# A change to a kernel

A Trainium2 kernel in Tile. Each change is traced through the code before it is run; then its result is given, and at the end why.

## The inputs

From the reference program:

~~~python
kernel_name = 'mk_sandwich_d1_jaxref_r4_25b501'
~~~

The reference program's inputs, by name, type and shape:

~~~text
L0_attn_hidden_states: float32 [16, 512, 256]
L0_attn_Wq: float32 [256, 256]
L0_attn_bq: float32 [256]
L0_attn_Wk: float32 [256, 256]
L0_attn_bk: float32 [256]
L0_attn_Wv: float32 [256, 256]
L0_attn_bv: float32 [256]
L0_ffn_ln_gamma: float32 [256]
L0_ffn_ln_beta: float32 [256]
L0_ffn_abel_w: float32 [256, 256]
L0_ffn_abel_b: float32 [256]
L0_ffn_moe_gate_w: float32 [256, 8]
L0_ffn_moe_gate_b: float32 [8]
L0_ffn_ew1: float32 [8, 256, 512]
L0_ffn_eb1: float32 [8, 512]
L0_ffn_ew2: float32 [8, 512, 256]
L0_ffn_eb2: float32 [8, 256]
L0_ffn_gens: float32 [3, 256, 256]
L0_ffn_gc_w: float32 [512, 1]
L0_ffn_gc_b: float32 [1]
~~~

## The kernel

This version passes the check below. Parts that the changes do not touch are left out, as marked.

~~~python
import math
from contextlib import ExitStack
import concourse.bass as bass
import concourse.tile as tile
from concourse import bass_isa, mybir
from concourse._compat import with_exitstack
from concourse.masks import make_identity
F32 = mybir.dt.float32
I32 = mybir.dt.int32
BF16 = mybir.dt.bfloat16
AF = mybir.ActivationFunctionType
ALU = mybir.AluOpType
AX = mybir.AxisListType
PSUM = bass.MemoryType.PSUM
P = 128
B, S, D = 16, 512, 256
H, HD, BLK = 16, 16, 64
NG = H // 4
E, HID = 8, 512
G = 256
PAGES = 2 * B * S // G + E - 1
ROW = D + 3
NOWHERE = 1 << 20
W = D + 1
NROT = 3
EPS = 1e-5
TAYLOR = 15
HALVINGS = 2
MOST_NORM = 8.0
MOST_HALVINGS = 100
BIG = 2.0**96
FAR = 2.0**80
ORDER = [1, 2, 0, 7, 3, 4, 5, 6]
MEET = [[(0, 320)], [(0, 512)], [(64, 448)], [(128, 256), (320, 512)]]
MET = [sum(hi - lo for lo, hi in runs) for runs in MEET]
PACKS = [
# ... lines 37 to 40 left out
BESIDE = ["pcpcc", "rpcceed", "ppcPpd", "rcpd", "cpcd", "cpPddd", "Pccrdd", "PccPcdd"]
BESIDE_BEFORE_LAST = [*BESIDE[:-1], "cccddc"]
BESIDE_LAST = ["eedcccc", "rcddc", "rc", "cccd", "ccccdddd", "rddcdd", "cr", ""]
LAST = "cllllrclrclrlrwwwwwwlllcwwllllcclwwwwllwlllcccccc" + 19 * "w" + 8 * "l"
EARLY_TURNS = 31
MOST = 68
KNOWN = 32
RUNS = [(0, 0, 1, 2), (1, 0, 0, 1), (1, 64, 7, 1), (2, 0, 3, 2), (3, 0, 5, 2)]
@with_exitstack
def kernel_body(ctx: ExitStack, tc: tile.TileContext, a: dict, out: bass.AP):
    nc = tc.nc
    x = a["x"]
    ENG = mybir.EngineType
    keep = ctx.enter_context(tc.tile_pool(name="keep", bufs=1))
    ident = keep.tile([P, P], F32, name="ident")
    make_identity(nc, ident)
    halves = keep.tile([P, 2, 4], F32, name="halves")
# ... lines 58 to 60 left out
    rot = keep.tile([P, 2, W], F32, name="rot")
    left = keep.tile([P, 1], I32, name="left")
    opened = keep.tile([P, 1], I32, name="opened")
    small_rows = keep.tile([P, NROT, 3, 2], F32, name="small_rows")
    sums = keep.tile([P, B * 4, H], F32, name="sums")
    spread = keep.tile([P, B, 2, 4], F32, name="spread")
    power = keep.tile([P, B, 2, 4], F32, name="power")
    above = keep.tile([P, B, 4], F32, name="above")
    whose = [
        keep.tile([1, n], I32, name=f"whose{i}")
        for i, n in enumerate((KNOWN, MOST - KNOWN, PAGES - MOST))
    ]
    gamma, beta = (keep.tile([P, 2], F32, name=n) for n in ("gamma", "beta"))
    gcw = [keep.tile([P, D], F32, name=f"gcw{i}") for i in range(2)]
    gcb = keep.tile([P, 1], F32, name="gcb")
    def constants():
        nc.sync.dma_start(gamma, a["gamma"])
        nc.sync.dma_start(beta, a["beta"])
        for i in range(2):
            nc.sync.dma_start(gcw[i], a["gcw"][i * D : (i + 1) * D].partition_broadcast(P))
        nc.sync.dma_start(gcb, a["gcb"].partition_broadcast(P))
    dram = ctx.enter_context(tc.tile_pool(name="dram", bufs=1, space=bass.MemoryType.DRAM))
    slots_d = dram.tile([PAGES * G, ROW], F32, name="slots_d")
    made_d = dram.tile([2 * B * S, W], F32, name="made_d")
    x1_d = dram.tile([B, P, 4, D], F32, name="x1_d")
    lin_d = dram.tile([B, P, 4, D], F32, name="lin_d")
    eb2r_d = dram.tile([E, W], F32, name="eb2r_d")
    stored = {}
    def scattered(key, inst, behind=None):
        tc.declare_no_dep(inst.ins, group=key, reason="no row is stored twice, or once it is read")
        tc.add_to_no_dep_group(key, inst.ins)
        stored.setdefault(key, []).append(inst.ins.name)
        if behind is not None:
            waits(inst, behind)
    def waits(inst, name):
        tc.add_manual_dep(
            inst.ins,
            name,
            mybir.DependencyInfo(mybir.DependencyClass.Sync, mybir.DependencyReason.DATA),
            reason="reads or overwrites what that stored",
        )
    def gathered(key, inst, until=None):
        for name in stored[key][:until]:
            waits(inst, name)
        tc.add_to_no_dep_group(key, inst.ins)
    def asked(slots, i):
        lo, hi = ((0, KNOWN), (KNOWN, MOST), (MOST, PAGES))[i]
        first = slots_d.bitcast(I32).rearrange("(n g) c -> n g c", g=G)[lo:hi, 0, D + 2]
        gathered(slots, nc.sync.dma_start(whose[i], first.unsqueeze(0)))
    def place(b, t, store=False, part=slice(0, 4), queues=(nc.sync,)):
        for c, p0, blk, n in RUNS:
            if not part.start <= c < part.stop:
                continue
            here = t[p0 : p0 + n * BLK, c, :]
            there = (out if store else x)[b, blk * BLK : (blk + n) * BLK, :]
            queue = queues[c % len(queues)]
            queue.dma_start(*((there, here) if store else (here, there)))
    def generators(rp):
        ga = rp.tile([P, NROT, 2, D], F32, name="ga")
        nc.sync.dma_start(ga, a["gens"].rearrange("g (k p) c -> p g k c", p=P))
        gt = rp.tile([P, NROT, 2, D], F32, name="gt")
        nc.sync.dma_start(gt, a["gens_t"].rearrange("g (k p) c -> p g k c", p=P))
        eb2t = rp.tile([P, 2, E], F32, name="eb2t")
        nc.sync.dma_start(eb2t, a["eb2_t"].rearrange("(k p) e -> p k e", p=P))
        return ga, gt, eb2t
    def unit(rp):
        eye = rp.tile([P, 2, D], F32, name="eye")
        nc.gpsimd.memset(eye, 0.0)
        for k in range(2):
            nc.gpsimd.tensor_copy(eye[:, k, k * P : (k + 1) * P], ident)
        return eye
    def halvings(rp, ga):
        rows = rp.tile([P, NROT, 2], F32, name="rowsums")
        nc.vector.tensor_reduce(rows, ga, AX.X, ALU.add, apply_absolute_value=True)
        rowmax = rp.tile([P, NROT], F32, name="rowmax")
        nc.vector.tensor_reduce(rowmax, rows, AX.X, ALU.max)
        norm = rp.tile([P, NROT], F32, name="norm")
        nc.gpsimd.partition_all_reduce(norm, rowmax, P, bass_isa.ReduceOp.max)
        expo = rp.tile([P, NROT], I32, name="expo")
        nc.vector.tensor_scalar(
            expo, norm.bitcast(I32), 23, None, ALU.logical_shift_right
        )
        more = rp.tile([P, NROT], I32, name="more")
# ... lines 144 to 146 left out
    def product(ps, lhs_t, rhs):
        for m in range(2):
            for k in range(2):
                nc.tensor.matmul(
                    ps[:, m, :],
                    lhs_t[:, k, m * P : (m + 1) * P],
                    rhs[:, k, :],
                    start=k == 0,
                    stop=k == 1,
                )
    def turned(rps, tag, x):
        ps = rps.tile([P, 2, D], F32, tag=tag, name="flip")
        for k in range(2):
            for m in range(2):
                nc.tensor.transpose(
                    ps[:, m, k * P : (k + 1) * P], x[:, k, m * P : (m + 1) * P], ident
                )
        return ps
    def rotated(rp, rps, tag, eb2t, ps, copy=nc.vector.tensor_copy):
        copy(rot[:, :, 0:D], ps)
        for k in range(2):
            junk = rp.tile([P, D], F32, name="junk")
# ... lines 169 to 172 left out
        ps = rps.tile([E, W], F32, tag=tag, name="eb2ps")
        for k in range(2):
            nc.tensor.matmul(ps, eb2t[:, k, :], rot[:, k, :], start=k == 0, stop=k == 1)
        eb2r = rp.tile([E, W], F32, name="eb2r")
        nc.vector.tensor_copy(eb2r, ps)
        nc.sync.dma_start(eb2r_d, eb2r)
    def rotations(rp, rps, tag, got, late):
        ga, gt, eb2t = got
        a2, a3, a3t, y = (rp.tile([P, 2, D], F32, name=n) for n in ("a2", "a3", "a3t", "y"))
        coef = [1.0 / math.factorial(n) for n in range(TAYLOR + 1)]
        def copy(dst, ps):
            (nc.scalar.copy if late else nc.vector.tensor_copy)(dst, ps)
        def multiplied(lhs_t, rhs):
            ps = rps.tile([P, 2, D], F32, tag=tag, name="power")
            product(ps, lhs_t, rhs)
            return ps
        def third(dst, n, x):
            nc.vector.tensor_scalar(dst, x, coef[n + 1], None, ALU.mult)
            nc.vector.scalar_tensor_tensor(dst, a2, coef[n + 2], dst, ALU.mult, ALU.add)
            for k in range(2):
                own = dst[:, k, k * P : (k + 1) * P]
                nc.vector.scalar_tensor_tensor(own, ident, coef[n], own, ALU.mult, ALU.add)
        def tested(g, i, x, most):
            rows = small_rows[:, g, i, :]
            nc.vector.tensor_reduce(rows, x, AX.X, ALU.add, apply_absolute_value=True)
            nc.vector.tensor_scalar(rows, rows, most, None, ALU.is_le)
# ... lines 199 to 243 left out
    def any_rotations():
        with tc.tile_pool(name="rots", bufs=1) as rp, tc.tile_pool(
            name="rotps", bufs=2, space=PSUM
        ) as rps:
# ... lines 248 to 250 left out
            expo = rp.tile([P, NROT], I32, name="scale_e")
            nc.vector.tensor_scalar(expo, more, -1.0, 127.0 - HALVINGS, ALU.mult, ALU.add)
            scale = rp.tile([P, NROT], I32, name="scale")
            nc.vector.tensor_scalar(scale, expo, 23, None, ALU.logical_shift_left)
            scale = scale.bitcast(F32)
            xx = rp.tile([P, NROT, 2, D], F32, name="xx")
            xt = rp.tile([P, NROT, 2, D], F32, name="xt")
# ... lines 258 to 263 left out
            for n in range(TAYLOR - 1, 0, -1):
                for g in range(NROT):
                    ps = rps.tile([P, 2, D], F32, tag="a", name="horner")
# ... lines 267 to 272 left out
            def square(g):
                ps = rps.tile([P, 2, D], F32, tag="a", name="sq")
                product(ps, xt[:, g], xx[:, g])
                ps_t = rps.tile([P, 2, D], F32, tag="b", name="sq_t")
                product(ps_t, xx[:, g], xt[:, g])
                nc.vector.tensor_copy(xx[:, g], ps)
                nc.scalar.copy(xt[:, g], ps_t)
# ... lines 280 to 286 left out
            ps = rps.tile([P, 2, D], F32, tag="a", name="r12")
            product(ps, xt[:, 1], xx[:, 2])
            nc.vector.tensor_copy(xx[:, 1], ps)
            ps = rps.tile([P, 2, D], F32, tag="a", name="r012")
# ... lines 291 to 293 left out
    def norms(pool, src, n):
        mv = pool.tile([P, 4, 2], F32, tag="mv", name="mv")
        for c in range(n):
            moments(pool, mv, src(c), c)
        return mv, deviations(pool, mv, n)
    def moments(pool, mv, src, c):
        st = pool.tile([P, 6], F32, tag="st", name="st")
        nc.vector.bn_stats(st, src)
        nc.vector.bn_aggr(mv[:, c, :], st)
    def deviations(pool, mv, n):
        rs = pool.tile([P, 4], F32, tag="rs", name="rs")
        nc.vector.tensor_scalar(rs[:, :n], mv[:, :n, 1], EPS, None, ALU.add)
        nc.gpsimd.tensor_tensor(rs[:, :n], rs[:, :n], neghalf[:, :n], ALU.pow)
        return rs
    def normed(dst, src, mv, rs, c):
        nc.vector.tensor_scalar(
            dst, src, mv[:, c, 0:1], rs[:, c : c + 1], ALU.subtract, ALU.mult
        )
    def flipped(pool, src, k):
        ps = pool.tile([P, 4, P], F32, tag="m", name="flip")
        for c in range(4):
            nc.tensor.transpose(ps[:, c, :], src[:, c, k * P : (k + 1) * P], ident)
        return ps.rearrange("p c t -> p (c t)")
    def met(c):
        at = 0
        for lo, hi in MEET[c]:
            yield slice(lo, hi), slice(at, at + hi - lo)
            at += hi - lo
    def attention(lowered, slots, ffn):
        att = ctx.enter_context(ExitStack())
        one = att.enter_context(tc.tile_pool(name="one", bufs=1))
        small = att.enter_context(tc.tile_pool(name="small", bufs=6))
        xp = att.enter_context(tc.tile_pool(name="xp", bufs=4))
        rt = att.enter_context(tc.tile_pool(name="route", bufs=1))
        ps_m = att.enter_context(tc.tile_pool(name="ps_m", bufs=3, space=PSUM))
        early = ctx.enter_context(ExitStack())
        right = {"side": "right"}
        first = early.enter_context(tc.tile_pool(name="first", bufs=1, **right))
        qk = early.enter_context(tc.tile_pool(name="qk", bufs=6, **right))
        pp = early.enter_context(tc.tile_pool(name="probs", bufs=8, **right))
        ps_s = early.enter_context(tc.tile_pool(name="ps_s", bufs=2, space=PSUM, **right))
        ps_o = early.enter_context(tc.tile_pool(name="ps_o", bufs=1, space=PSUM, **right))
        added = [first.tile([P, NG, S], F32, name=f"added_{n}") for n in "qk"]
        def weight(name, cols):
            t = first.tile([P, 2, cols], F32, name=name)
            nc.scalar.dma_start(t, a[name].rearrange("(k p) c -> p k c", p=P))
            return t
        def const(name, shape, src, queue=nc.scalar):
            t = one.tile(shape, F32, name=name)
            queue.dma_start(t, src)
            return t
        xs = {}
        def load(b):
            xs[b] = xp.tile([P, 4, D], F32, name="x")
            place(b, xs[b])
        in_order = att.enter_context(ExitStack())
        in_order.enter_context(
            tc.manual_schedule(engines={ENG.PE, ENG.DVE, ENG.Activation, ENG.Pool})
        )
        load(0)
        wq, wk = weight("wq", D), weight("wk", D)
        bq, bk = const("bq", [P, NG], a["bq"]), const("bk", [P, NG], a["bk"])
        owns = const("owns", [P, 2], a["owns"])
        row = {}
        for name in ("row_q", "row_k"):
            row[name] = pp.tile([P, 2, S], F32, tag="p", name=name)
            nc.scalar.dma_start(row[name], a[name])
        wv = weight("wv", D)
        bv = const("bv", [P, D], a["bv"].partition_broadcast(P))
        warm = one.tile([P, 1], F32, name="warm")
        nc.scalar.activation(warm, ident[:, 0:1], AF.Exp)
        load(1)
        if not lowered:
            got = generators(one)
        load(2)
        wa = const("wa", [P, 2, D + E], a["wa"].rearrange("(k p) c -> p k c", p=P), nc.sync)
        ba = const("ba", [P, D + E], a["ba"].partition_broadcast(P), nc.sync)
        lower = const("lower", [P, 4, E * E], a["lower"], nc.sync)
        if not lowered:
            constants()
        vals = []
        for i in range(2):
            v = first.tile([P, 4, H, 32], F32, name=f"vals{i}")
            vals.append(v)
        def blank(v):
            nc.gpsimd.memset(v, 0.0)
            nc.gpsimd.memset(v[:, :, :, HD : HD + 1], 1.0)
        def add_rows():
            for t, name, bias in zip(added, ("row_q", "row_k"), (bq, bk)):
                for g in range(NG):
                    own = bias[:, g : g + 1]
                    less = (own, ALU.add, ALU.subtract)
                    if name == "row_q" or lowered:
                        less = (None, ALU.add)
                    nc.vector.tensor_scalar(t[:, g, :], row[name][:, g % 2, :], own, *less)
        tops = []
        for i in range(4 if lowered else 0):
            t = one.tile([P, 4, P], F32, name=f"tops{i}")
# ... lines 392 to 394 left out
        def project(b):
            mv = small.tile([P, 4, 2], F32, tag="mv", name="mv")
# ... lines 397 to 402 left out
            h = one.tile([P, 4, D], F32, name="h")
# ... lines 404 to 406 left out
            ht = one.tile([P, 2, S], F32, name="ht")
# ... lines 408 to 410 left out
            hk = one.tile([P, 2, S], F32, name="hk")
            def queries_or_keys(u, i):
                kept, w, src = ((qs, wq, ht), (ks, wk, hk))[i]
                ps = ps_m.tile([P, S], F32, tag="m", name="proj")
# ... lines 415 to 422 left out
                for odd in range(2):
                    g = 2 * u + odd
                    t = qk.tile([P, S], F32, tag="qk"[i], name="qk")
# ... lines 426 to 429 left out
            def values(c):
                ps = ps_m.tile([P, D], F32, tag="m", name="projv")
# ... lines 432 to 463 left out
        def largest(b, g):
            q, k = qs[b, g], ks[b, g]
            top = tops[(b * NG + g) % 4]
            for c in range(4):
                for two_heads in range(2):
                    ps = ps_s.tile([P, 2, S], F32, tag="s", name="score")
# ... lines 470 to 484 left out
        def scores(b, g, pack):
            q, k = qs[b, g], ks[b, g]
            ps = [ps_s.tile([P, 2, S], F32, tag="s", name="score") for _ in range(2)]
# ... lines 488 to 497 left out
            for i in range(2):
                pr = pp.tile([P, 2, S], F32, tag="p", name="prob")
# ... lines 500 to 502 left out
        def weigh(b, g, pack, got):
            first, last = pack is PACKS[0], pack is PACKS[-1]
            if first:
                pos[0] = ps_o.tile([P, S], F32, tag="o", name="att")
# ... lines 507 to 516 left out
            if last:
                if g == 0:
                    outs[b] = one.tile([P, NG, S], F32, tag="outs", name="outs", bufs=2)
                nc.scalar.copy(outs[b][:, g, :], po)
        pos = {}
        def close(b):
            o = outs.pop(b)
            ctxs = one.tile([P, 4, D], F32, tag="passing", name="ctxs")
            mv = small.tile([P, 4, 2], F32, tag="mv", name="mv")
            for c in range(4):
                ps = ps_m.tile([P, H, 32], F32, tag="m", name="back")
# ... lines 528 to 533 left out
                rec = (
                    small.tile([P, H], F32, name="rec") if lowered else sums[:, 4 * b + c, :]
# ... lines 536 to 548 left out
            mv1 = small.tile([P, 4, 2], F32, tag="mv", name="mv")
# ... lines 550 to 572 left out
            rows = one.tile([P, 2, 4, ROW], F32, name="rows", bufs=2)
# ... lines 574 to 578 left out
            xn = one.tile([P, 2, S], F32, tag="passing", name="xn")
# ... lines 580 to 588 left out
            lin = one.tile([P, 4, D + E], F32, name="lin")
            for c in range(4):
                ps = ps_m.tile([P, D + E], F32, tag="m", name="abel")
# ... lines 592 to 618 left out
        before = one.tile([P, 2, P], BF16, name="before")
# ... lines 620 to 623 left out
        number = one.tile([P, 2, 4, E], F32, name="number")
# ... lines 625 to 630 left out
        empty = one.tile([P, ROW], F32, name="empty")
        nc.gpsimd.memset(empty, 0.0)
        nc.gpsimd.memset(empty.bitcast(I32)[:, D : D + 1], NOWHERE)
        count = one.tile([P, 5, E], F32, name="count")
        nc.vector.memset(count[:, 4, :], 0.0)
        filled = one.tile([P, E], F32, name="filled")
        nc.vector.memset(filled, 0.0)
        behind = one.tile([P, E], F32, name="behind")
        nc.vector.memset(behind, 0.0)
        def route(b, lg, rows):
            big = [P, 4, E, E]
            over = rt.tile(big, F32, name="over")
            ties = rt.tile(big, F32, name="ties")
# ... lines 644 to 658 left out
            rank = rt.tile([P, 4, E], F32, name="rank")
            nc.vector.tensor_reduce(rank, over, AX.X, ALU.add)
            chosen = rt.tile([P, 2, 4, E], F32, name="chosen")
            for r in range(2):
                nc.vector.tensor_scalar(chosen[:, r], rank, float(r), None, ALU.is_equal)
            either = rt.tile([P, 4, E], BF16, name="either")
            nc.vector.tensor_scalar(either, rank, 2.0, None, ALU.is_lt)
            which = rt.tile([P, 2, 4, E], F32, name="which")
# ... lines 667 to 672 left out
            first = rt.tile([P, 4], F32, name="top")
            nc.vector.tensor_reduce(first, lg, AX.X, ALU.max)
            work = rt.tile([P, 2, 4, E], F32, name="work")
            nc.vector.tensor_tensor(work[:, 0], chosen[:, 1], lg, ALU.mult)
            apart = rt.tile([P, 4], F32, name="apart")
# ... lines 678 to 684 left out
            whom = rt.tile([P, 2, 4], F32, name="whom")
# ... lines 686 to 695 left out
            ps = ps_m.tile([P, 2, 4, E], F32, tag="m", name="places")
# ... lines 697 to 710 left out
            place_ = rt.tile([P, 4, E], F32, name="place_")
            nc.vector.tensor_tensor(place_, ps[:, 0], count[:, 0:4, :], ALU.add)
            whole = rt.tile([P, E], I32, name="whole")
# ... lines 714 to 717 left out
            now = rt.tile([P, E], F32, name="now")
            nc.vector.tensor_copy(now, whole)
            used = rt.tile([P, 1], F32, name="used")
            nc.vector.tensor_reduce(used, filled, AX.X, ALU.add)
            more = rt.tile([P, E], F32, name="more")
            nc.vector.tensor_tensor(more, now, filled, ALU.subtract)
            earlier = rt.tile([P, E, E], F32, name="earlier")
            nc.vector.tensor_tensor(
                earlier, under, more.unsqueeze(1).to_broadcast([P, E, E]), ALU.mult
            )
            yield
            ahead = rt.tile([P, E], F32, name="ahead")
            nc.vector.tensor_reduce(ahead, earlier, AX.X, ALU.add)
            nc.vector.scalar_tensor_tensor(
                ahead, ahead, used, filled, ALU.add, ALU.subtract
            )
            step = rt.tile([P, E], F32, name="step")
            nc.vector.scalar_tensor_tensor(
                step, ahead, float(G), behind, ALU.mult, ALU.subtract
            )
            edge = rt.tile([P, E], F32, name="edge")
            nc.vector.tensor_scalar(edge, filled, float(G), None, ALU.mult)
            wide = [P, 4, E]
            further = rt.tile(wide, F32, name="further")
# ... lines 742 to 755 left out
            slot = rt.tile([P, 2, 4], F32, name="slot")
            nc.vector.tensor_reduce(slot, work, AX.X, ALU.add)
            slot_i = rt.tile([P, 2, 4], I32, name="slot_i")
            nc.vector.tensor_copy(slot_i, slot)
            nc.vector.tensor_scalar(more, more, 0.0, None, ALU.is_gt)
            nc.vector.tensor_tensor(more, more, step, ALU.mult)
            nc.vector.tensor_tensor(behind, behind, more, ALU.add)
            nc.vector.tensor_copy(filled, now)
            if b == B - 1:
                nc.vector.tensor_reduce(used, filled, AX.X, ALU.add)
                nc.vector.tensor_copy(opened, used)
            return slot_i
        turns, taken, late = iter(()), 0, []
        if not lowered:
            turns = rotations(one, ps_m, "m", got, late)
        for v in vals:
            blank(v)
        ahead = project(0)
        for _ in range(3):
            next(ahead)
        add_rows()
        for _ in range(5):
            next(ahead)
        emptied = nc.sync.dma_start(
            slots_d.rearrange("(n p) c -> p n c", p=P),
            empty.unsqueeze(1).to_broadcast([P, PAGES * G // P, ROW]),
        ).ins.name
        if not lowered:
            nc.vector.tensor_scalar(gcb, gcb, 0.5, None, ALU.mult)
        packs = [(b, g, pack) for b in range(B) for g in range(NG) for pack in PACKS]
        ready = {}
        def prepare(n):
            if n < len(packs):
                b, g, pack = packs[n]
                if lowered and pack is PACKS[0]:
                    largest(b, g)
                ready[n] = scores(b, g, pack)
        none = iter(())
        beside = {"p": none, "P": project(1), "c": none, "d": none, "e": none, "r": turns}
        beside["p"] = ahead
        for n, pieces in enumerate(("ppppP", "pP", "pPPP")):
            prepare(n)
            for which in pieces:
                next(beside[which])
        for b in range(B):
            for rest in (beside["p"], beside["e"]):
                assert next(rest, None) is None
            beside["p"] = beside["P"]
            beside["P"] = project(b + 2) if b + 2 < B else none
            beside["e"] = beside["d"]
            beside["d"] = beside["c"]
            beside["c"] = close(b - 1) if b > 0 else none
            if 0 < b and b + 2 < B:
                load(b + 2)
            pieces = BESIDE
            if b + 2 >= B:
                pieces = BESIDE_LAST if b + 1 == B else BESIDE_BEFORE_LAST
            for g in range(NG):
                now = 3 * (b * NG + g)
                prepare(now + 3)
                for n in range(now, now + 3):
                    weigh(*packs[n], ready.pop(n))
                for half in range(2):
                    prepare(now + 4 + half)
                    for which in pieces[2 * g + half]:
                        if which == "r" and b + 1 < B:
                            if taken == EARLY_TURNS:
                                continue
                            taken += 1
                        next(beside[which], None)
                if b == KNOWN * G // (2 * S) + 2 and g == 0:
                    asked(slots, 0)
        for which in ("p", "d", "e"):
            assert next(beside[which], None) is None
        early.close()
        ready, beside["w"] = second_weights(ffn)
        beside["l"] = close(B - 1)
        late.append(True)
        for which in LAST:
            next(beside[which], None)
        for which in ("c", "l", "w", "r"):
            assert next(beside[which], None) is None
        in_order.close()
        att.close()
        return ready
    def second_weights(ffn):
        right = {"side": "right"}
        four = ffn.enter_context(tc.tile_pool(name="wfour", bufs=4, **right))
        one = ffn.enter_context(tc.tile_pool(name="wone", bufs=1, **right))
        ps_e = ffn.enter_context(tc.tile_pool(name="pw_e", bufs=4, space=PSUM, **right))
        w2t = {}
        def load(e):
            w2t[e] = four.tile([P, 2, HID], F32, tag="w2t", name="w2t")
            nc.sync.dma_start(w2t[e], a["ew2_t"][e].rearrange("(k p) c -> p k c", p=P))
        for e in range(4):
            load(e)
        w2 = one.tile([P, E, HID // P, W], F32, name="w2")
        eb2r = one.tile([P, E, W], F32, name="eb2r_b")
        def multiplied():
            for e in range(E):
                for m in range(HID // P):
                    ps = ps_e.tile([P, W], F32, tag="e", name="w2r")
                    for k in range(2):
                        nc.tensor.matmul(
                            ps,
                            w2t[e][:, k, m * P : (m + 1) * P],
                            rot[:, k, :],
                            start=k == 0,
                            stop=k == 1,
                        )
                    nc.scalar.copy(w2[:, e, m, :], ps)
                    if m == HID // P - 1 and e + 4 < E:
                        load(e + 4)
                    yield
            nc.sync.dma_start(eb2r, eb2r_d.partition_broadcast(P))
        return (four, ps_e, w2, eb2r), multiplied()
    def experts(slots, results, judged, ffn, ready):
        four, ps_e, w2, eb2r = ready
        one = ffn.enter_context(tc.tile_pool(name="wtests", bufs=1))
        two = ffn.enter_context(tc.tile_pool(name="wtwo", bufs=2))
        three = ffn.enter_context(tc.tile_pool(name="wthree", bufs=3))
        small = ffn.enter_context(tc.tile_pool(name="wsmall", bufs=8))
        ps_h = ffn.enter_context(tc.tile_pool(name="pw_h", bufs=2, space=PSUM))
        ps_t = ffn.enter_context(tc.tile_pool(name="pw_t", bufs=2, space=PSUM))
        def fetch(n):
            i = sum(n >= first for first in (KNOWN, MOST))
            at = n - (0, KNOWN, MOST)[i]
            e = nc.values_load(
                whose[i][0:1, at : at + 1],
                engines=[ENG.SP, ENG.PE, ENG.DVE],
                min_val=0,
                max_val=E - 1,
                skip_runtime_bounds_check_because="each is below E, or 0",
            )
            w1 = four.tile([P, 2 * HID + HID // P], F32, name="w1")
            nc.sync.dma_start(w1, a["w1"][bass.ds(e, 1)].rearrange("e p c -> p (e c)"))
            rows = two.tile([P, 2, ROW], F32, name="rows", bufs=7)
            gathered(
                slots,
                nc.sync.dma_start(
                    rows, slots_d[n * G : (n + 1) * G, :].rearrange("(j p) c -> p j c", p=P)
                ),
            )
            return e, w1, rows
        def flip(rows):
            ps = ps_t.tile([P, 2, 2, P], F32, name="flip")
            xn = two.tile([P, 2, G], F32, name="xn")
            for k in range(2):
                for j in range(2):
                    nc.tensor.transpose(
                        ps[:, k, j, :], rows[:, j, k * P : (k + 1) * P], ident
                    )
            for k in range(2):
                nc.scalar.activation(
                    xn[:, k, :],
                    ps[:, k].rearrange("p j t -> p (j t)"),
                    AF.Identity,
                    bias=beta[:, k : k + 1],
                    scale=gamma[:, k : k + 1],
                )
            return xn
        def hidden(w1, xn, h, half):
            pair = ps_h.tile([P, 2, G], F32, name="hid_ps")
            for m in range(2 * half, 2 * half + 2):
                for k in range(2):
                    nc.tensor.matmul(
                        pair[:, m % 2, :],
                        w1[:, k * HID + m * P : k * HID + (m + 1) * P],
                        xn[:, k, :],
                        start=k == 0,
                        stop=k == 1,
                    )
            for m in range(2 * half, 2 * half + 2):
                nc.scalar.activation(
                    h[:, m, :],
                    pair[:, m % 2, :],
                    AF.Gelu,
                    bias=w1[:, 2 * HID + m : 2 * HID + m + 1],
                )
        def result(e, rows, h, made, j):
            ps = ps_e.tile([P, W], F32, tag="e", name="eo")
            for m in range(HID // P):
                nc.tensor.matmul(
                    ps,
                    h[:, m, j * P : (j + 1) * P],
                    w2[:, bass.ds(e, 1), m, :].rearrange("p e d -> p (e d)"),
                    start=m == 0,
                    stop=m == HID // P - 1,
                )
            nc.vector.tensor_tensor(
                made[:, j, :],
                ps,
                eb2r[:, bass.ds(e, 1), :].rearrange("p e d -> p (e d)"),
                ALU.add,
            )
            nc.vector.tensor_scalar(
                made[:, j, :], made[:, j, :], rows[:, j, D + 1 : D + 2], None, ALU.mult
            )
            scatter = nc.gpsimd.indirect_dma_start(
                made_d,
                bass.IndirectOffsetOnAxis(rows.bitcast(I32)[:, j, D : D + 1], 0),
                made[:, j, :],
                None,
                bounds_check=2 * B * S - 1,
                oob_is_err=False,
            )
            scattered(results, scatter)
        def leave(b, until):
            x1 = three.tile([P, 4, D], F32, name="x1")
            nc.sync.dma_start(x1, x1_d[b])
            abel = three.tile([P, 4, D], F32, name="abel")
            nc.sync.dma_start(abel, lin_d[b])
            yield
            gate = small.tile([P, 4], F32, name="gate")
            back = power[:, b, 1]
            for half in range(2):
# ... lines 972 to 974 left out
                for c in range(2 * half, 2 * half + 2):
                    junk = two.tile([P, D], F32, name="junk")
# ... lines 977 to 979 left out
            xi = two.tile([P, 4, D], F32, name="xi")
# ... lines 981 to 987 left out
            moe = two.tile([P, 2, 4, W], F32, name="moe")
# ... lines 989 to 998 left out
            g = small.tile([P, 4], F32, name="g")
            mv = small.tile([P, 4, 2], F32, tag="mv", name="mv")
            rs = small.tile([P, 4], F32, tag="rs", name="rs")
            off = small.tile([P, 4], F32, name="off")
            def gates(part):
                nc.vector.tensor_tensor(y[:, part], y[:, part], moe[:, 1, part], ALU.add)
                nc.vector.tensor_tensor(gate[:, part], gate[:, part], y[:, part, D], ALU.add)
                nc.scalar.activation(g[:, part], gate[:, part], AF.Tanh, bias=gcb, scale=0.5)
            def other(part):
                nc.vector.tensor_tensor(
                    y[:, part, 0:D], y[:, part, 0:D], abel[:, part], ALU.subtract
                )
                nc.vector.tensor_scalar(g[:, part], g[:, part], 0.5, 0.5, ALU.mult, ALU.add)
                nc.vector.tensor_tensor(g[:, part], g[:, part], back[:, part], ALU.mult)
            def mixed(c):
                nc.vector.scalar_tensor_tensor(
                    xi[:, c, :], y[:, c, 0:D], g[:, c : c + 1], xi[:, c, :], ALU.mult, ALU.add
                )
                moments(small, mv, xi[:, c, :], c)
            def scales(part):
                nc.vector.scalar_tensor_tensor(
                    rs[:, part], spread[:, b, 1, part], EPS, mv[:, part, 1], ALU.mult, ALU.add
                )
                nc.gpsimd.tensor_tensor(rs[:, part], rs[:, part], neghalf[:, part], ALU.pow)
            def shifts(part):
                nc.vector.scalar_tensor_tensor(
                    off[:, part], mv[:, part, 0], -1.0, rs[:, part], ALU.mult, ALU.mult
                )
                nc.vector.tensor_tensor(off[:, part], off[:, part], above[:, b, part], ALU.add)
            def normed_mix(c):
                nc.scalar.activation(
                    xi[:, c, :],
                    xi[:, c, :],
                    AF.Identity,
                    bias=off[:, c : c + 1],
                    scale=rs[:, c : c + 1],
                )
            def stored_sum(part, queues=(nc.sync,)):
                nc.vector.tensor_tensor(x1[:, part], x1[:, part], xi[:, part], ALU.add)
                place(b, x1, store=True, part=part, queues=queues)
# ... lines 1039 to 1060 left out
            else:
# ... lines 1062 to 1065 left out
                mixed(1)
                scales(first)
                gates(second)
                other(second)
                shifts(first)
                normed_mix(0)
                normed_mix(1)
                mixed(2)
                mixed(3)
                scales(second)
                stored_sum(first)
                shifts(second)
                normed_mix(2)
                normed_mix(3)
                stored_sum(second, (nc.sync, nc.scalar))
                yield
        def sane(least, i):
            flat = sums.rearrange("p c h -> p (c h)")
            n = B * H
            flat = flat[:, i * n : (i + 1) * n]
            fine = two.tile([P, n], F32, name="fine")
            nc.vector.tensor_scalar(fine, flat, 1 / FAR, None, ALU.is_ge)
            nc.vector.scalar_tensor_tensor(fine, flat, FAR, fine, ALU.is_le, ALU.mult)
            nc.vector.tensor_reduce(least[:, i : i + 1], fine, AX.X, ALU.min)
        def judge(least):
            some = one.tile([P, 1], F32, name="some")
            nc.vector.tensor_reduce(some, least, AX.X, ALU.min)
            few = one.tile([P, 1], F32, name="few")
            nc.vector.tensor_reduce(few, small_rows.rearrange("p g i k -> p (g i k)"), AX.X, ALU.min)
            nc.vector.tensor_tensor(some, some, few, ALU.min)
            nc.vector.tensor_scalar(some, some, 0.5, None, ALU.is_lt)
            most = one.tile([P, 1], F32, name="most")
            nc.gpsimd.partition_all_reduce(most, some, P, bass_isa.ReduceOp.max)
            nc.vector.tensor_scalar(left, most, 0.5, None, ALU.is_gt)
        last = [min((b + 1) * 2 * S // G + E - 2, MOST - 1) for b in range(B)]
# ... lines 1101 to 1103 left out
        until = {}
        least = one.tile([P, 4], F32, name="least")
        in_order = {ENG.PE, ENG.DVE, ENG.Activation, ENG.Pool}
        more = nc.values_load(opened[0:1, 0:1], min_val=0, max_val=PAGES)
        with tc.If(more > MOST), tc.manual_schedule(engines=in_order):
            asked(slots, 2)
            for n in range(MOST, PAGES):
                e, w1, rows = fetch(n)
                xn = flip(rows)
                h = two.tile([P, HID // P, G], F32, name="hid")
                made = four.tile([P, 2, W], F32, name="made")
                for half in range(2):
                    hidden(w1, xn, h, half)
                for half in range(2):
                    result(e, rows, h, made, half)
        with tc.manual_schedule(engines=in_order):
            fetched = [fetch(n) for n in range(3)]
            xns = [flip(fetched[n][2]) for n in range(2)]
            h = two.tile([P, HID // P, G], F32, name="hid")
            for half in range(2):
                hidden(fetched[0][1], xns[0], h, half)
            leaving = {}
            def go_on(n, half):
                for b in leaving:
                    for _ in range(paces[half].get(n - last[b], 0)):
                        next(leaving[b])
            for n in range(MOST):
                if n + 3 < MOST:
                    fetched.append(fetch(n + 3))
                if n == KNOWN // 2:
                    asked(slots, 1)
                if n + 3 in last:
                    b = last.index(n + 3)
                    leaving[b] = leave(b, until)
                if n + 2 < MOST:
                    xns.append(flip(fetched[n + 2][2]))
                e, _, rows = fetched[n]
                made = four.tile([P, 2, W], F32, name="made")
                later = two.tile([P, HID // P, G], F32, name="hid")
                for half in range(2):
                    if n + 1 < MOST:
                        hidden(fetched[n + 1][1], xns[n + 1], later, half)
                    result(e, rows, h, made, half)
                    if n + 1 < MOST:
                        go_on(n, half)
                h = later
                if n in last:
                    until[last.index(n)] = len(stored[results])
                if judged and n < 4:
                    sane(least, n)
                elif judged and n == 4:
                    judge(least)
            go_on(MOST - 1, 0)
            next(leaving[B - 1])
            for b in range(B):
                for _ in leaving[b]:
                    pass
    def layer(lowered, slots, results):
        with ExitStack() as ffn:
            ready = attention(lowered, slots, ffn)
            experts(slots, results, not lowered, ffn, ready)
    layer(False, "slots", "made")
    again = nc.values_load(left[0:1, 0:1], min_val=0, max_val=1)
    with tc.If(again > 0):
        any_rotations()
        layer(True, "slots again", "made again")
def _laid_out(i):
    import numpy as np
    f = {n: np.asarray(v) for n, v in i.items()}
    t = f["L0_attn_hidden_states"].dtype
    def paired(w):
        w = w.reshape(*w.shape[:-1], NG // 2, 2, 4, HD)
        return np.swapaxes(w, -3, -2).reshape(*w.shape[:-4], D)
    def apart(b):
        wide = np.zeros((NG // 2, 2, 4, 2, HD), t)
        for odd in range(2):
            wide[:, odd, :, odd] = b.reshape(NG // 2, 2, 4, HD)[:, odd]
        return wide.reshape(NG, P).T
    block = np.repeat(ORDER, BLK)
    row_q, row_k = np.zeros((4, 2, HD, 2, S), t), np.zeros((4, 2, HD, 2, S), t)
    owns = np.zeros((4, 2, HD, 2), t)
    for odd in range(2):
        owns[:, odd, :, odd] = 1.0
        row_k[:, 1 - odd, 0, odd] = -1.0
        for n in range(8):
            meets = {0, 7, n} | ({n - 1, n + 1} & set(range(8)))
# ... lines 1190 to 1192 left out
    lower = np.broadcast_to(np.tril(np.ones((E, E), t), -1).reshape(-1), (P, 4, E * E))
    def cols(v):
        return v.reshape(-1, P).T
    got = {
# ... lines 1197 to 1226 left out
def kernel(**inputs):
# ... lines 1228 to 1231 left out
    for name, v in _laid_out(inputs).items():
        arrays[f"in_{name}"] = v
        args[name] = nc.dram_tensor(
            f"in_{name}", v.shape, mybir.dt.from_np(v.dtype), kind="ExternalInput"
        ).ap()
    out = nc.dram_tensor("out_x", (B, S, D), F32, kind="ExternalOutput").ap()
# ... lines 1238 to 1241 left out
~~~

## The check

Each version is built for the chip and then run in the instruction-level simulator with its race detector on. The run must end, and the outputs must be finite and agree with the reference within bounds. A version can fail by a data race, a semaphore race, a deadlock, NaN or inf, wrong values, a read of memory that it has not written, or a refusal by the build. The simulator fills memory that was never written with NaN and refuses most reads of bytes that still belong to an earlier tile. Tile gives a tile its slot at its first write; tiles of one tag take their slots in the order in which the code first writes them, while other ready work may be reordered; a deadlock over slots is found when the kernel is built.

## Change 1, to the kernel above

~~~diff
--- before.py
+++ after.py
@@ -40,10 +40,9 @@
 ]
 BESIDE = ["pcpcc", "rpcceed", "ppcPpd", "rcpd", "cpcd", "cpPddd", "Pccrdd", "PccPcdd"]
 BESIDE_BEFORE_LAST = [*BESIDE[:-1], "cccddc"]
-BESIDE_LAST = ["eedcccc", "rcddc", "rc", "cccd", "ccccdddd", "rddcdd", "cr", ""]
-LAST = "cllllrclrclrlrwwwwwwlllcwwllllcclwwwwllwlllcccccc" + 19 * "w" + 8 * "l"
+BESIDE_LAST = ["eedccc", "ccc", "cr", "cdd", "rccd", "rccccdddd", "cddddr", "cr"]
+LAST = "clllllrclrlcwwwwwwlrllcwwllllcclcwwwwllcccwlllcc" + 19 * "w" + 8 * "l"
 EARLY_TURNS = 31
-MOST = 68
 KNOWN = 32
 RUNS = [(0, 0, 1, 2), (1, 0, 0, 1), (1, 64, 7, 1), (2, 0, 3, 2), (3, 0, 5, 2)]
 @with_exitstack
@@ -60,15 +59,13 @@
     neghalf = halves[:, 0, :]
     rot = keep.tile([P, 2, W], F32, name="rot")
     left = keep.tile([P, 1], I32, name="left")
-    opened = keep.tile([P, 1], I32, name="opened")
     small_rows = keep.tile([P, NROT, 3, 2], F32, name="small_rows")
     sums = keep.tile([P, B * 4, H], F32, name="sums")
     spread = keep.tile([P, B, 2, 4], F32, name="spread")
     power = keep.tile([P, B, 2, 4], F32, name="power")
     above = keep.tile([P, B, 4], F32, name="above")
     whose = [
-        keep.tile([1, n], I32, name=f"whose{i}")
-        for i, n in enumerate((KNOWN, MOST - KNOWN, PAGES - MOST))
+        keep.tile([1, n], I32, name=f"whose{i}") for i, n in enumerate((KNOWN, PAGES - KNOWN))
     ]
     gamma, beta = (keep.tile([P, 2], F32, name=n) for n in ("gamma", "beta"))
     gcw = [keep.tile([P, D], F32, name=f"gcw{i}") for i in range(2)]
@@ -104,7 +101,7 @@
             waits(inst, name)
         tc.add_to_no_dep_group(key, inst.ins)
     def asked(slots, i):
-        lo, hi = ((0, KNOWN), (KNOWN, MOST), (MOST, PAGES))[i]
+        lo, hi = ((0, KNOWN), (KNOWN, PAGES))[i]
         first = slots_d.bitcast(I32).rearrange("(n g) c -> n g c", g=G)[lo:hi, 0, D + 2]
         gathered(slots, nc.sync.dma_start(whose[i], first.unsqueeze(0)))
     def place(b, t, store=False, part=slice(0, 4), queues=(nc.sync,)):
@@ -334,9 +331,9 @@
         ps_s = early.enter_context(tc.tile_pool(name="ps_s", bufs=2, space=PSUM, **right))
         ps_o = early.enter_context(tc.tile_pool(name="ps_o", bufs=1, space=PSUM, **right))
         added = [first.tile([P, NG, S], F32, name=f"added_{n}") for n in "qk"]
-        def weight(name, cols):
+        def weight(name, cols, queue=nc.scalar):
             t = first.tile([P, 2, cols], F32, name=name)
-            nc.scalar.dma_start(t, a[name].rearrange("(k p) c -> p k c", p=P))
+            queue.dma_start(t, a[name].rearrange("(k p) c -> p k c", p=P))
             return t
         def const(name, shape, src, queue=nc.scalar):
             t = one.tile(shape, F32, name=name)
@@ -358,19 +355,18 @@
         for name in ("row_q", "row_k"):
             row[name] = pp.tile([P, 2, S], F32, tag="p", name=name)
             nc.scalar.dma_start(row[name], a[name])
-        wv = weight("wv", D)
-        bv = const("bv", [P, D], a["bv"].partition_broadcast(P))
+        wv = weight("wv", D, nc.sync)
+        bv = const("bv", [P, D], a["bv"].partition_broadcast(P), nc.sync)
         warm = one.tile([P, 1], F32, name="warm")
         nc.scalar.activation(warm, ident[:, 0:1], AF.Exp)
         load(1)
-        if not lowered:
-            got = generators(one)
-        load(2)
         wa = const("wa", [P, 2, D + E], a["wa"].rearrange("(k p) c -> p k c", p=P), nc.sync)
         ba = const("ba", [P, D + E], a["ba"].partition_broadcast(P), nc.sync)
         lower = const("lower", [P, 4, E * E], a["lower"], nc.sync)
         if not lowered:
             constants()
+            got = generators(one)
+        load(2)
         vals = []
         for i in range(2):
             v = first.tile([P, 4, H, 32], F32, name=f"vals{i}")
@@ -378,14 +374,14 @@
         def blank(v):
             nc.gpsimd.memset(v, 0.0)
             nc.gpsimd.memset(v[:, :, :, HD : HD + 1], 1.0)
-        def add_rows():
-            for t, name, bias in zip(added, ("row_q", "row_k"), (bq, bk)):
-                for g in range(NG):
-                    own = bias[:, g : g + 1]
-                    less = (own, ALU.add, ALU.subtract)
-                    if name == "row_q" or lowered:
-                        less = (None, ALU.add)
-                    nc.vector.tensor_scalar(t[:, g, :], row[name][:, g % 2, :], own, *less)
+        def add_rows(i):
+            name = ("row_q", "row_k")[i]
+            for g in range(NG):
+                own = (bq, bk)[i][:, g : g + 1]
+                less = (own, ALU.add, ALU.subtract)
+                if name == "row_q" or lowered:
+                    less = (None, ALU.add)
+                nc.vector.tensor_scalar(added[i][:, g, :], row[name][:, g % 2, :], own, *less)
         tops = []
         for i in range(4 if lowered else 0):
             t = one.tile([P, 4, P], F32, name=f"tops{i}")
@@ -755,15 +751,12 @@
             )
             slot = rt.tile([P, 2, 4], F32, name="slot")
             nc.vector.tensor_reduce(slot, work, AX.X, ALU.add)
-            slot_i = rt.tile([P, 2, 4], I32, name="slot_i")
+            slot_i = rt.tile([P, 2, 4], I32, name="slot_i", bufs=2)
             nc.vector.tensor_copy(slot_i, slot)
             nc.vector.tensor_scalar(more, more, 0.0, None, ALU.is_gt)
             nc.vector.tensor_tensor(more, more, step, ALU.mult)
             nc.vector.tensor_tensor(behind, behind, more, ALU.add)
             nc.vector.tensor_copy(filled, now)
-            if b == B - 1:
-                nc.vector.tensor_reduce(used, filled, AX.X, ALU.add)
-                nc.vector.tensor_copy(opened, used)
             return slot_i
         turns, taken, late = iter(()), 0, []
         if not lowered:
@@ -771,17 +764,16 @@
         for v in vals:
             blank(v)
         ahead = project(0)
-        for _ in range(3):
-            next(ahead)
-        add_rows()
-        for _ in range(5):
+        for i in range(2):
+            for _ in range(3):
+                next(ahead)
+            add_rows(i)
+        for _ in range(2):
             next(ahead)
         emptied = nc.sync.dma_start(
             slots_d.rearrange("(n p) c -> p n c", p=P),
             empty.unsqueeze(1).to_broadcast([P, PAGES * G // P, ROW]),
         ).ins.name
-        if not lowered:
-            nc.vector.tensor_scalar(gcb, gcb, 0.5, None, ALU.mult)
         packs = [(b, g, pack) for b in range(B) for g in range(NG) for pack in PACKS]
         ready = {}
         def prepare(n):
@@ -807,6 +799,8 @@
             beside["c"] = close(b - 1) if b > 0 else none
             if 0 < b and b + 2 < B:
                 load(b + 2)
+            if b == 1 and not lowered:
+                nc.vector.tensor_scalar(gcb, gcb, 0.5, None, ALU.mult)
             pieces = BESIDE
             if b + 2 >= B:
                 pieces = BESIDE_LAST if b + 1 == B else BESIDE_BEFORE_LAST
@@ -819,7 +813,7 @@
                     prepare(now + 4 + half)
                     for which in pieces[2 * g + half]:
                         if which == "r" and b + 1 < B:
-                            if taken == EARLY_TURNS:
+                            if b == 0 or taken == EARLY_TURNS:
                                 continue
                             taken += 1
                         next(beside[which], None)
@@ -845,9 +839,13 @@
         ps_e = ffn.enter_context(tc.tile_pool(name="pw_e", bufs=4, space=PSUM, **right))
         w2t = {}
         def load(e):
-            w2t[e] = four.tile([P, 2, HID], F32, tag="w2t", name="w2t")
+            if e % 2:
+                t = four.tile([P, 2 * HID + HID // P], F32, tag="w1", name="w2t")
+                w2t[e] = t[:, 0 : 2 * HID].rearrange("p (k c) -> p k c", k=2)
+            else:
+                w2t[e] = four.tile([P, 2, HID], F32, tag="w2t", name="w2t")
             nc.sync.dma_start(w2t[e], a["ew2_t"][e].rearrange("(k p) c -> p k c", p=P))
-        for e in range(4):
+        for e in range(E):
             load(e)
         w2 = one.tile([P, E, HID // P, W], F32, name="w2")
         eb2r = one.tile([P, E, W], F32, name="eb2r_b")
@@ -864,8 +862,6 @@
                             stop=k == 1,
                         )
                     nc.scalar.copy(w2[:, e, m, :], ps)
-                    if m == HID // P - 1 and e + 4 < E:
-                        load(e + 4)
                     yield
             nc.sync.dma_start(eb2r, eb2r_d.partition_broadcast(P))
         return (four, ps_e, w2, eb2r), multiplied()
@@ -878,16 +874,14 @@
         ps_h = ffn.enter_context(tc.tile_pool(name="pw_h", bufs=2, space=PSUM))
         ps_t = ffn.enter_context(tc.tile_pool(name="pw_t", bufs=2, space=PSUM))
         def fetch(n):
-            i = sum(n >= first for first in (KNOWN, MOST))
-            at = n - (0, KNOWN, MOST)[i]
             e = nc.values_load(
-                whose[i][0:1, at : at + 1],
+                whose[0][0:1, n : n + 1] if n < KNOWN else whose[1][0:1, n - KNOWN : n - KNOWN + 1],
                 engines=[ENG.SP, ENG.PE, ENG.DVE],
                 min_val=0,
                 max_val=E - 1,
                 skip_runtime_bounds_check_because="each is below E, or 0",
             )
-            w1 = four.tile([P, 2 * HID + HID // P], F32, name="w1")
+            w1 = four.tile([P, 2 * HID + HID // P], F32, tag="w1", name="w1")
             nc.sync.dma_start(w1, a["w1"][bass.ds(e, 1)].rearrange("e p c -> p (e c)"))
             rows = two.tile([P, 2, ROW], F32, name="rows", bufs=7)
             gathered(
@@ -1097,26 +1091,13 @@
             most = one.tile([P, 1], F32, name="most")
             nc.gpsimd.partition_all_reduce(most, some, P, bass_isa.ReduceOp.max)
             nc.vector.tensor_scalar(left, most, 0.5, None, ALU.is_gt)
-        last = [min((b + 1) * 2 * S // G + E - 2, MOST - 1) for b in range(B)]
+        last = [(b + 1) * 2 * S // G + E - 2 for b in range(B)]
         paces = [{k: 1 for k in range(-3, 2)}, {}]
         paces[0].update({2: 3, 3: 2, 4: 2})
         paces[1].update({4: 1})
         until = {}
         least = one.tile([P, 4], F32, name="least")
-        in_order = {ENG.PE, ENG.DVE, ENG.Activation, ENG.Pool}
-        more = nc.values_load(opened[0:1, 0:1], min_val=0, max_val=PAGES)
-        with tc.If(more > MOST), tc.manual_schedule(engines=in_order):
-            asked(slots, 2)
-            for n in range(MOST, PAGES):
-                e, w1, rows = fetch(n)
-                xn = flip(rows)
-                h = two.tile([P, HID // P, G], F32, name="hid")
-                made = four.tile([P, 2, W], F32, name="made")
-                for half in range(2):
-                    hidden(w1, xn, h, half)
-                for half in range(2):
-                    result(e, rows, h, made, half)
-        with tc.manual_schedule(engines=in_order):
+        with tc.manual_schedule(engines={ENG.PE, ENG.DVE, ENG.Activation, ENG.Pool}):
             fetched = [fetch(n) for n in range(3)]
             xns = [flip(fetched[n][2]) for n in range(2)]
             h = two.tile([P, HID // P, G], F32, name="hid")
@@ -1127,24 +1108,24 @@
                 for b in leaving:
                     for _ in range(paces[half].get(n - last[b], 0)):
                         next(leaving[b])
-            for n in range(MOST):
-                if n + 3 < MOST:
+            for n in range(PAGES):
+                if n + 3 < PAGES:
                     fetched.append(fetch(n + 3))
                 if n == KNOWN // 2:
                     asked(slots, 1)
                 if n + 3 in last:
                     b = last.index(n + 3)
                     leaving[b] = leave(b, until)
-                if n + 2 < MOST:
+                if n + 2 < PAGES:
                     xns.append(flip(fetched[n + 2][2]))
                 e, _, rows = fetched[n]
                 made = four.tile([P, 2, W], F32, name="made")
                 later = two.tile([P, HID // P, G], F32, name="hid")
                 for half in range(2):
-                    if n + 1 < MOST:
+                    if n + 1 < PAGES:
                         hidden(fetched[n + 1][1], xns[n + 1], later, half)
                     result(e, rows, h, made, half)
-                    if n + 1 < MOST:
+                    if n + 1 < PAGES:
                         go_on(n, half)
                 h = later
                 if n in last:
@@ -1153,7 +1134,7 @@
                     sane(least, n)
                 elif judged and n == 4:
                     judge(least)
-            go_on(MOST - 1, 0)
+            go_on(PAGES - 1, 0)
             next(leaving[B - 1])
             for b in range(B):
                 for _ in leaving[b]:
~~~

### Trace

1. The hunks, in the diff's order.
 - The strings BESIDE_LAST and LAST are rewritten and MOST is removed.
 - `opened` goes, and `whose` becomes two tiles of 32 and PAGES-32 entries.
 - `asked` gets two ranges.
 - `weight` gets a queue argument, and wv and bv move to nc.sync.
 - `generators` and `load(2)` move after `constants()`.
 - `add_rows` takes an index and is called twice during project(0).
 - `slot_i` gets bufs=2, and the write of `opened` is removed.
 - The gcb halving moves to b == 1, and "r" is skipped at b == 0.
 - Odd w2t tiles take tag "w1" of wfour, and all eight are loaded up front.
 - `fetch` picks one of two `whose` tiles.
 - `last` is uncapped, the tc.If over late pages is removed, and the loop runs to PAGES.

2. Page ranges. PAGES = 2*16*512/256 + 7 = 71, so `whose[1]` has 39 entries and `asked(slots, 1)` reads pages 32 to 70, 39 values. `fetch(31)` reads whose[0][31], `fetch(32)` reads whose[1][0], and `fetch(70)` reads whose[1][38]. Who writes whose[1] first? `asked(slots, 1)` runs at n = 16, while `fetch(32)` is issued at n = 29. whose[0] is asked at b = 32*256/1024+2 = 10 as before. No index leaves a tile.

3. Unused pages 68 to 70 are now always computed. Their rows come from `emptied`, which covers PAGES*G/P = 142 blocks: zeros with NOWHERE in column D. Expert 0 is taken, the result is multiplied by column D+1 = 0, and the scatter at 1<<20 exceeds `bounds_check=2 * B * S - 1` with oob_is_err=False. Finite values are dropped, and the slots reads wait through `gathered`.

4. The removed If. It held asked(slots, 2), the fetches and the scatters for n >= 68. Its scatters were first in stored[results]; now they come last. Does a batch read made_d too early? last[b] = 4(b+1)+6: 10 for b = 0, 66 for b = 14, 70 for b = 15. A batch's rows lie in pages up to 4(b+1)+7-1, which equals last[b]. `until[...] = len(stored[results])` is set after page last[b]'s two results, so the prefix covers them. Nothing else read `opened`.

5. The leave generators. For b = 0, leave starts at n = 7. Keys -3..1 give 5 calls, key 2 gives 3, key 3 gives 2, and key 4 gives 2 plus 1: 13. For b = 15 it starts at n = 67: three calls in the loop, one by go_on(70, 0), one by `next(leaving[B - 1])`, as with 67 formerly. For b = 14, n = 70 is key 4: two calls make 12, and the drain takes the rest. Neither exceeds the calls made for other batches, so no StopIteration arises. x1 and abel have 3 slots, moe and xi 2; batch 13 (last 62) finished at n = 66, leaving two batches alive.

6. wfour. Tags w2t and w1 have four slots each. Loads e = 0,2,4,6 fill w2t and 1,3,5,7 fill w1, so no load waits for a sibling. The odd view `t[:, 0 : 2 * HID].rearrange(...)` is [128, 2, 512], the same shape as the even tiles. The w1 size (1028 floats) is unchanged as maximum, so the pool does not grow. Does fetch(0) deadlock on slot 0? It needs the e = 1 matmuls, which sit in `multiplied`, exhausted by LAST and the following assert before `experts` runs. All 32 "w" matmul pieces come earlier on PE. Closed.

7. Space. The right-hand pools take about 16448+16384+8224 for wfour and 32896+8224 for wone, some 82 KB, against early's about 96 KB. slot_i adds 32 bytes; `opened` and a 3-entry tile go. No growth of note.

8. Start-up. wv and bv on SP are plain DMAs. `got` is made under `not lowered`, before `rotations(one, ps_m, "m", got, late)`. gcb is halved once at b == 1 with lowered false, long after its DMA and before the only printed use in `leave`; the lowered layer does not repeat it.

9. add_rows. Previously both halves were written after 3 pieces of project(0); now added[0] is written after 3 and added[1] after 6, then 2 more pieces, 8 in all. Is added[1] read in pieces 4 to 6? The readers of `added` lie in omitted lines of queries_or_keys, and the piece order lies in omitted project lines. The row tiles in tag "p" of `pp` (8 slots) stay readable: two are taken by rows, and the first probabilities come only with prepare(0). The printed lines do not show a read before the write; this stays a risk.

10. The counts of close pieces. BESIDE gives c 15, d 11, e 2: 28. BESIDE_BEFORE_LAST gives c 16. The new BESIDE_LAST: e 2; d 1+2+1+4+4 = 12; c 3+3+1+1+2+4+1+1 = 16. close(13): 16+12 = 28, as the assertion on "d" needs. close(12): 15 c at b = 13, 11 d at b = 14, 2 e: 28. close(14): 16 plus LAST's c 1+1+1+1+2+1+3+2 = 12: 28. close(15): l 5+1+1+1+2+4+1+2+3 = 20, plus 8: 28. w: 6+2+4+1 = 13, plus 19: 32 = E*4, the assert's call issuing the eb2r load.

11. Interleaving of close(14) against close(13). In the new string close(13)'s piece 17 runs first; c7 then c8 run before 18 and 19; c10 before 20; c14 before 21-24; c15 before 25-28. In BESIDE c7 precedes 18, c10 precedes 20 and c15 precedes 25; in the old last string c14 precedes 21. Only c8 before 18 is new. Single-buffered tiles at stake are `lin`, "passing" and the rt tiles. `xn` shares "passing" with `ctxs`; the regular order already writes the next ctxs (c1) with the older close at piece 15. `lin` comes later in close than xn. Piece 8 reaching `lin` or `route` is not shown; the bodies are partly left out.

12. The "r" turns. Early: three per batch for b = 1..14 is 42, capped at 31, so taken still reaches 31. BESIDE_LAST has r 5 and LAST has 3; formerly 4 and 4. Total 39 both ways, so the exhaustion assert holds.

13. Order of r against w. Formerly every r preceded the first w: `clrlrwwwwww`. Now `clllllrclrlcwwwwwwlrll` places the 39th r after six w pieces. A w piece reads `rot[:, k, :]`, written by `rotated`. Is rot written in call 39? Then six matmuls would read unwritten bytes. The body and yields of `rotations` are left out (199-243), so which call reaches `rotated` is not printed. Calls use `next(..., None)`, so call 39 may be surplus or hold only a tail. The question remains open.

14. slot_i with two buffers only loosens its reuse. The lowered layer has empty turns, builds fresh pools and needs no `opened`; its tops branch is untouched.

15. Weighing. All printed counts, indices, slots and waits close. The riskiest new access is the first w's read of `rot` before the 39th r, which no printed line closes; the nearest one is the unchanged total of 39 and the exhaustion assert. Next is the late add_rows(1). If either read came first it would be an unwritten read. Since the printed lines show no fault, a pass is expected.

Verdict before the run: it passes the check (chance of passing: 70 in 100).

### Result

The version passed the check. It also gave the right result on a Trainium2 chip.

## Why change 1 passed

A near version deadlocked:

~~~text
DeadlockException: Deadlock detected!
Tile w1_9175 (needed by I-9166, BassTileConditionalBlock from kernel.py::1110) is waiting for a slot of tag 'w1' (without tag= or offset=, a tile's tag is its name) of pool 'wfour' (bufs=4); only 3 of that tag's slots are held (by w1_9129, w1_9138, w1_9147), but this control-flow block can't start until as many are free as its body uses.
Tile x1_10581 (needed by I-10582, InstDMACopy from kernel.py::965) is waiting for a slot of tag 'x1' (without tag= or offset=, a tile's tag is its name) of pool 'wthree' (bufs=3); all of that tag's slots are held by x1_10030, x1_10305, x1_9795.
[cut]
~~~

From that version to this one (the hunks that bear on the fault; 19 others are left out):

~~~diff
--- before.py
+++ after.py
@@ -846,7 +840,11 @@
         w2t = {}
         def load(e):
-            w2t[e] = four.tile([P, 2, HID], F32, tag="w2t", name="w2t")
+            if e % 2:
+                t = four.tile([P, 2 * HID + HID // P], F32, tag="w1", name="w2t")
+                w2t[e] = t[:, 0 : 2 * HID].rearrange("p (k c) -> p k c", k=2)
+            else:
+                w2t[e] = four.tile([P, 2, HID], F32, tag="w2t", name="w2t")
             nc.sync.dma_start(w2t[e], a["ew2_t"][e].rearrange("(k p) c -> p k c", p=P))
-        for e in range(4):
+        for e in range(E):
             load(e)
         w2 = one.tile([P, E, HID // P, W], F32, name="w2")
@@ -888,5 +882,5 @@
                 skip_runtime_bounds_check_because="each is below E, or 0",
             )
-            w1 = four.tile([P, 2 * HID + HID // P], F32, name="w1")
+            w1 = four.tile([P, 2 * HID + HID // P], F32, tag="w1", name="w1")
             nc.sync.dma_start(w1, a["w1"][bass.ds(e, 1)].rearrange("e p c -> p (e c)"))
             rows = two.tile([P, 2, ROW], F32, name="rows", bufs=7)
@@ -1104,20 +1098,6 @@
         until = {}
         least = one.tile([P, 4], F32, name="least")
-        in_order = {ENG.PE, ENG.DVE, ENG.Activation, ENG.Pool}
-        with tc.manual_schedule(engines=in_order):
+        with tc.manual_schedule(engines={ENG.PE, ENG.DVE, ENG.Activation, ENG.Pool}):
             fetched = [fetch(n) for n in range(3)]
-            more = nc.values_load(opened[0:1, 0:1], min_val=0, max_val=PAGES)
-        with tc.If(more > MOST), tc.manual_schedule(engines=in_order):
-            asked(slots, 2)
-            for n in range(MOST, PAGES):
-                e, w1, rows = fetch(n)
-                xn = flip(rows)
-                h = two.tile([P, HID // P, G], F32, name="hid")
-                made = four.tile([P, 2, W], F32, name="made")
-                for half in range(2):
-                    hidden(w1, xn, h, half)
-                for half in range(2):
-                    result(e, rows, h, made, half)
-        with tc.manual_schedule(engines=in_order):
             xns = [flip(fetched[n][2]) for n in range(2)]
             h = two.tile([P, HID // P, G], F32, name="hid")
@@ -1129,6 +1109,6 @@
                     for _ in range(paces[half].get(n - last[b], 0)):
                         next(leaving[b])
-            for n in range(MOST):
-                if n + 3 < MOST:
+            for n in range(PAGES):
+                if n + 3 < PAGES:
                     fetched.append(fetch(n + 3))
                 if n == KNOWN // 2:
~~~

The place most likely to break was the slot supply of tag "w1" in `wfour`, which has four slots and now holds the odd second-layer weights as well as the page weights. The rule comes from the message: a control-flow block "can't start until as many are free as its body uses".

In the near version `fetched = [fetch(n) for n in range(3)]` stood before `with tc.If(more > MOST)`. Its three tiles (likely w1_9129, w1_9138 and w1_9147) are last read by `hidden` calls written after the block. The body fetches pages 68, 69 and 70, three tiles, while one slot was free. The block waited for readers placed behind it. The x1 line is likely a consequence.

The kernel before the change had the same If and was protected by its place ahead of the three fetches.

This version has no such block in `experts`: `for n in range(PAGES)` takes pages 68 to 70 one slot at a time. When trip n asks for `fetch(n + 3)`, `hidden` for page n has already been issued, so pages n+1 to n+3 need three of four slots. The four odd weights are read in `multiplied`, which the assert after LAST exhausts before `experts` starts. Unused pages scatter to `NOWHERE`, which `bounds_check=2 * B * S - 1` drops.

The trace in hindsight. One count proves false: step 13 speaks of six matmuls, but each `w` piece runs two (`for k in range(2)`), so six pieces before the 39th r are twelve matmuls; its question is unaffected. Step 6 decided the shared "w1" tag for the handover from the weights to `fetch(0)`. Step 4 checked the removed If only for data order, not for the slots it demands at once, and no step counted the w1 tiles alive in the page loop (three of four).

The recounts hold: 28 pieces per close, 32 w, 39 r, 142 blocks, 13 leave calls.

Steps 9, 11 and 13 rested on left-out lines of `project`, `queries_or_keys`, `close` and `rotations`. The result settles steps 9 and 13 for this input: neither `added[1]` nor `rot` is read before it is written. It also settles that step 11's order builds and ends.

To carry over. When a conditional block that takes pool tiles is moved or removed, count the slots its body needs at once against those held by tiles whose last readers are written after it, and recount the live tiles of the loop that replaces it.
